# A change to a kernel

A Trainium2 kernel in raw Bass. Each change is traced through the code before it is run; then its result is given, and at the end why.

## The inputs

From the reference program:

~~~python
kernel_name = 'mk_vit_tower_cls_d1_tok_img1024_r4_3e3c8e'
~~~

The reference program's inputs, by name, type and shape:

~~~text
x: float32 [16, 3, 96, 96]
cls_tok: float32 [1, 1, 256]
L0_tok_W: float32 [768, 256]
L0_attn_slope_rate: float32 [8, 1, 1]
L0_attn_qkvu_w: float32 [1024, 256]
L0_attn_qkvu_b: float32 [1024]
L0_attn_out_w: float32 [256, 256]
L0_attn_out_b: float32 [256]
L0_attn_theta: float32 [8, 1, 32]
L0_ffn_w1: float32 [1024, 256]
L0_ffn_b1: float32 [1024]
L0_ffn_w2: float32 [256, 1024]
L0_ffn_b2: float32 [256]
~~~

## The kernel

This version passes the check below. Parts that the changes do not touch are left out, as marked.

~~~python
from contextlib import ExitStack
import concourse.bass as bass
from concourse import mybir
F32 = mybir.dt.float32
F32R = mybir.dt.float32r
BF16 = mybir.dt.bfloat16
ALU = mybir.AluOpType
ACT = mybir.ActivationFunctionType
AX_X = mybir.AxisListType.X
P = 128
B = 16
IMG, PATCH, CH = 96, 16, 3
GRID = IMG // PATCH
N = GRID * GRID + 1
T = B * N
TT = (T + P - 1) // P
TP = TT * P
TX = (B - 2) * N + P
D = 256
KD = D // P
KF = CH * PATCH * PATCH // P
H, DH = 8, 32
F = 1024
FT = F // P
HB = B // 2
HN = HB * N
PAIRS = HB // 2
QP = 2
QUARTERS = 2 * PAIRS // QP
QN = 2 * QP * N
TILE_QUARTER = [(min(P * (i + 1), T) - 1) // QN for i in range(TT)]
NA = H // 2
LN_EPS, RMS_EPS, Q_EPS = 1e-5, 1e-6, 1e-8
MAGIC = 1.5 * 2.0 ** 23
TWO_PI = (6.28125, 1.9350051879882812e-3, 3.0198e-07)
PI_SAFE = 3.1415925
C_QKVU, C_B1, C_B2, C_THETA = 0, 4 * KD, 4 * KD + FT, 5 * KD + FT
N_COLS = 6 * KD + FT
R_SLOPE, R_VB, R_OB, R_CLS = 0, H, H + D, H + 2 * D
N_ROW = H + 3 * D
S_ID, S_RAMP, S_TRIL, S_CLS = 0, P, P + N, P + 2 * N
N_CONST = P + 2 * N + TT
CONSTS = 12
W_CHUNKS = 3
ACC_BANKS, ACC_BANKS_LATE = (0, 1, 4, 5, 6, 7), (0, 1)
B_TR, B_OUT, B_SCORE = 2, 2, 4
FFN1_BANK = [4, 0, 6, 2]
def tok(i):
    return min(P, T - P * i)
def vit_block(nc, patches, w_tok, w_qkvu, w_out, w1, w2, cols, row, consts, out):
    ctx = ExitStack()
    with ctx:
        def sb(name, shape, dt=F32):
            return ctx.enter_context(nc.sbuf_tensor(name, shape, dt))
        def sem(name):
            return ctx.enter_context(nc.semaphore(name))
# ... lines 57 to 85 left out
        rotT = sb("rotT", [P, 2, NA, T])
# ... lines 87 to 92 left out
        wo = sb("wo", [P, KD, D])
        hb = sb("hb", [P, TT, D])
        rms = sb("rms", [P, TT])
        rrms = sb("rrms", [P, TT])
        w1s = sb("w1s", [P, FT, D])
        w1q = sb("w1q", [P, FT, D], BF16)
        w2s = sb("w2s", [P, KD, F])
        w2q = sb("w2q", [P, KD, F], BF16)
        wmax = sb("wmax", [P, FT + KD])
        wscale = sb("wscale", [P, FT + KD])
        winv = sb("winv", [P, FT + KD])
        mxh = sb("mxh", [P, TT])
        mx1 = sb("mx1", [P, TT])
        gm = sb("gm", [P, 2, 2])
        sc = sb("sc", [P, 2, 2])
        hmx = sb("hmx", [P, FT])
        deq = sb("deq", [P, 4, FT + KD])
        q1 = sb("q1", [P, KD, T], BF16)
        stats2 = sb("stats2", [P, TT, 6])
        mv2 = sb("mv2", [P, TT, 2])
        veps2 = sb("veps2", [P, TT])
        rstd2 = sb("rstd2", [P, TT])
        h2, xn2 = sb("h2", [P, TT, D]), xn
        wT = wq[:, :, :].rearrange("p k f -> p (k f)").bitcast(BF16)
        w1T = wT[:, 0:KD * F].rearrange("p (k f) -> p k f", k=KD)
        w2T = wT[:, KD * F:2 * KD * F].rearrange("p (t d) -> p t d", t=FT)
        xflat = xraw[:, :, :, :].rearrange("p a b c -> p (a b c)")
        xh = xflat[:, 0:2 * KD * T].rearrange("p (s t) -> p s t", t=T)
        hT = rotT[:, :, :, :].rearrange("p a b t -> p (a b) t")
        q2 = rot[:, :, :, :, :].rearrange("p a b c t -> p (a b c t)").bitcast(BF16).rearrange("p (f t) -> p f t", t=T)
        res = y
        ps = ctx.enter_context(nc.psum_tensor("ps", [P, 8, 512], F32))
# ... lines 125 to 137 left out
        acc_read_dve, acc_read_act = sem("acc_read_dve"), sem("acc_read_act")
# ... lines 139 to 141 left out
        v_odd_in = [sem(f"v_odd_in{hf}") for hf in range(2)]
        rot_done = sem("rot_done")
        rotT_in = [[sem(f"rotT_in{x}{hf}") for hf in range(2)] for x in range(2)]
        score_done, em_done, pv_done = sem("score_done"), sem("em_done"), sem("pv_done")
        y_done, sq_done = sem("y_done"), sem("sq_done")
        hb_done = sem("hb_done")
        rrms_done = sem("rrms_done")
        ln2_stat, ln2_mv, ln2_veps, ln2_rstd = sem("ln2_stat"), sem("ln2_mv"), sem("ln2_veps"), sem("ln2_rstd")
        mxh_done, mx1_step = sem("mxh_done"), sem("mx1_step")
        xn2_done = sem("xn2_done")
        ident_done, wmax_done, wscale_done = sem("ident_done"), sem("wmax_done"), sem("wscale_done")
        deq_step = sem("deq_step")
        winv_done, wround_done, wquant_done = sem("winv_done"), sem("wround_done"), sem("wquant_done")
        mx_done, gmax_done, scale_step = sem("mx_done"), sem("gmax_done"), sem("scale_step")
        q1_round, q1_done = sem("q1_round"), sem("q1_done")
        ffn1_done, hT_done, hmax_done = sem("ffn1_done"), sem("hT_done"), sem("hmax_done")
        inv_done = sem("inv_done")
        deq1_done, deq2_done = sem("deq1_done"), sem("deq2_done")
        q2_round_act, q2_round_dve, q2_round_pool = sem("q2_round_act"), sem("q2_round_dve"), sem("q2_round_pool")
        q2_done = sem("q2_done")
        resb_done = sem("resb_done")
        ffn2_done, res_done, stored = sem("ffn2_done"), sem("res_done"), sem("stored")
        block = ctx.enter_context(nc.Block())
        acc_order = [("tok", i) for i in range(TT)]
        acc_order += [(x, 0, m) for x in "qk" for m in range(KD)]
        acc_order += [("v", 0, p) for p in range(PAIRS)] + [("q", 1, m) for m in range(KD)] + [("u", 0, 0)]
        n_early = len(acc_order)
        acc_order += [("u", 0, 1), ("k", 1, 0), ("k", 1, 1)] + [("v", 1, p) for p in range(PAIRS)] + [("ssq", 0)]
        acc_order += [("u", 1, m) for m in range(KD)] + [("out", 0), ("wT", 0), ("ssq", 1), ("out", 1), ("wT", 1)]
        acc_order += [("ln2", 0), ("wT", 2), ("ln2", 1), ("ssq", 2), ("out", 2)]
        n_late = len(acc_order)
        last_bank = {("wT", 3): 4, ("ssq", 3): 6, ("out", 3): 5, ("out", 4): 7,
                     ("ln2", 2): 0, ("ln2", 3): 2, ("ln2", 4): 3}
        acc_order += list(last_bank)
        by_act = ("q", "k", "u", "wT", "ln2")
        banks = [ACC_BANKS[n % 6] if n < n_early else ACC_BANKS_LATE[n % 2] if n < n_late else last_bank[what]
                 for n, what in enumerate(acc_order)]
        def acc_bank(*what):
            return banks[acc_order.index(what)]
        def acc_ready(*what):
            return acc_order.index(what) + 1
        def acc_read(n):
            act = acc_order[n][0] in by_act
            return (acc_read_act if act else acc_read_dve,
                    sum((a[0] in by_act) == act for a in acc_order[:n + 1]))
        def read_value(*what):
            return acc_read(acc_order.index(what))[1]
        def last_in_bank(bank, before):
            return max(n for n in range(before) if banks[n] == bank)
        def ssq_tiles(g):
            return range(g, g + 1) if g < 3 else range(3, TT)
        def quarter_view(ap, qt):
            return ap[:, :, qt * QN:(qt + 1) * QN].rearrange("q k (p e n) -> q k p e n", e=2, n=N)
        def rounding_f(ft):
            return ft % 2 == 1
        def rounding_pool(ft):
            return ft in (4, 6)
        @block.sync
        def _(sp):
            kc = KF // W_CHUNKS
            for c in range(W_CHUNKS):
                cut = slice(c * kc, (c + 1) * kc)
                sp.dma_start(wtok[:, cut, :], w_tok[:, cut, :]).then_inc(wtok_in[c], 16)
                sp.dma_start(xraw[:, 0, cut, :], patches[0][:, cut, :]).then_inc(x0_in[c], 16)
            for i in range(1, TT):
                sp.dma_start(xraw[:, i, :, :], patches[i]).then_inc(x_in[i], 16)
                if 1 < i < 2 + KD:
                    sp.dma_start(wq[:, i - 2, :], w_qkvu[:, i - 2, :]).then_inc(wq_in[i - 2], 16)
            sp.dma_start(w1s[:, :, :], w1).then_inc(w1_in, 16)
            sp.dma_start(wo[:, :, :], w_out).then_inc(wo_in, 16)
            sp.dma_start(w2s[:, :, :], w2).then_inc(w2_in, 16)
            for hf in range(2):
                for x in range(2):
                    sp.wait_ge(rot_done, 4 * hf + 2 * x + 2)
                    for c in range(2):
                        sp.dma_start(rotT[:, x, c::2, hf * HN:(hf + 1) * HN],
                                     rot[64 * c:64 * c + 64, x, :, :, :]).then_inc(rotT_in[x][hf], 16)
                sp.wait_ge(acc_read_dve, read_value("v", hf, PAIRS - 1))
                cut = slice(hf * PAIRS, (hf + 1) * PAIRS)
                sp.dma_start(v_odd[64:P, cut, :], v[N:N + 64, cut, :]).then_inc(v_odd_in[hf], 16)
            for m in range(KD):
                for hf in range(2):
                    cut = slice(hf * HN, (hf + 1) * HN)
                    sp.wait_ge(res_done, 2 * m + hf + 1)
                    sp.dma_start(out[m][:, cut], res[:, m, cut]).then_inc(stored, 16)
            sp.wait_ge(stored, 16 * 2 * KD)
        @block.gpsimd
        def _(pool):
            nc.gpsimd.memset(filler[:, :], 1.0).then_inc(filler_set, 1)
            pool.dma_start(vec[:, :], cols).then_inc(small_in, 16)
            pool.dma_start(cst[:, :], consts).then_inc(small_in, 16)
            pool.dma_start(rowb[:, :], row.partition_broadcast(P)).then_inc(row_in, 16)
            nc.gpsimd.memset(ones[:, :], 1.0).then_inc(consts_set, 1)
            nc.gpsimd.memset(magic[:, :], MAGIC).then_inc(consts_set, 1)
            nc.gpsimd.memset(minus_magic[:, :], -MAGIC).then_inc(consts_set, 1)
            nc.gpsimd.memset(half_pi[:, :], PI_SAFE / 2).then_inc(consts_set, 1)
            nc.gpsimd.memset(minus_half[:, :], -0.5).then_inc(consts_set, 1)
            nc.gpsimd.memset(mxh[:, TT - 1:TT], -3e38).then_inc(consts_set, 1)
            nc.gpsimd.memset(mv2[:, TT - 1, :], 0.0).then_inc(consts_set, 1)
            nc.gpsimd.memset(veps2[:, TT - 1:TT], 1.0).then_inc(consts_set, 1)
            for k in range(KD):
                nc.gpsimd.memset(sq[:, k, T:TP], 0.0).then_inc(consts_set, 1)
            for xt in (xT_hi, xT_lo):
                nc.gpsimd.memset(xt[:, :, T:TX].bitcast(F32), 0.0).then_inc(consts_set, 1)
            pool.wait_ge(consts_set, CONSTS)
            pool.wait_ge(row_in, 16)
            def inv_sqrt(dst, src, n):
                return nc.gpsimd.tensor_tensor(dst, src, minus_half[0:n, 0:dst.shape[1]], ALU.pow)
            def wq_low(c):
                k, cut = c // 2, slice(c % 2 * 2 * D, (c % 2 + 1) * 2 * D)
                pool.wait_ge(wq_hi_done, k + 1)
                nc.gpsimd.tensor_tensor(wq_lo[:, k, cut], wq[:, k, cut], wq_hi[:, k, cut].bitcast(F32),
                                        ALU.subtract).then_inc(wq_lo_pool, 1)
            for i in range(TT):
                pool.wait_ge(ln1_veps, i + 1)
                inv_sqrt(rstd[0:tok(i), i:i + 1], veps[0:tok(i), i:i + 1], tok(i)).then_inc(ln1_rstd, 1)
                if 1 <= i < 3:
                    wq_low(i - 1)
            for i in range(TT):
                pool.wait_ge(h_ready, i + 1)
                nc.gpsimd.tensor_tensor(hb[0:tok(i), i, :], h[0:tok(i), i, :], rowb[0:tok(i), R_OB:R_OB + D],
                                        ALU.add).then_inc(hb_done, 1)
            def scale_weights(a):
                pool.wait_ge(winv_done, a + 1)
                for j in range((0, FT)[a], (FT, FT + KD)[a]):
                    src = w1s[:, j, :] if a == 0 else w2s[:, j - FT, :]
                    nc.gpsimd.tensor_scalar(src, src, winv[:, j:j + 1], MAGIC, ALU.mult, ALU.add).then_inc(wround_done, 1)
            def rms_scale(g):
                tiles = ssq_tiles(g)
                pool.wait_ge(acc_read_dve, read_value("ssq", g))
                inv_sqrt(rrms[:, tiles.start:tiles.stop], rms[:, tiles.start:tiles.stop], P).then_inc(rrms_done, 1)
            def ln2_scale(lo, hi):
                pool.wait_ge(ln2_veps, hi)
                inv_sqrt(rstd2[:, lo:hi], veps2[:, lo:hi], P).then_inc(ln2_rstd, 1)
            scale_weights(0)
            scale_weights(1)
# ... lines 278 to 285 left out
            def largest(a):
                pool.wait_ge(mx_done, a + 1)
                nc.gpsimd.partition_all_reduce(gm[:, a, 1:2], gm[:, a, 0:1], P,
                                               bass.bass_isa.ReduceOp.max).then_inc(gmax_done, 1)
            deq_n = [0]
            def dequant(a):
                cut, b = ((slice(0, FT), vec[:, C_B1:C_B1 + FT]), (slice(FT, FT + KD), vec[:, C_B2:C_B2 + KD]))[a]
                def then(ins):
                    deq_n[0] += 1
                    ins.then_inc(deq_step, 1)
                    pool.wait_ge(deq_step, deq_n[0])
                pool.wait_ge(inv_done, a + 1)
                then(nc.gpsimd.tensor_scalar(deq[:, 0, cut], wscale[:, cut], sc[:, a, 0:1], None, ALU.mult))
                then(nc.gpsimd.tensor_scalar(deq[:, 1, cut], winv[:, cut], sc[:, a, 1:2], None, ALU.mult))
                then(nc.gpsimd.tensor_tensor(deq[:, 2, cut], b, deq[:, 1, cut], ALU.mult))
                then(nc.gpsimd.tensor_scalar(deq[:, 2, cut], deq[:, 2, cut], MAGIC, MAGIC, ALU.add, ALU.subtract))
                nc.gpsimd.tensor_tensor(deq[:, 3, cut], deq[:, 2, cut], deq[:, 0, cut], ALU.mult)\
                    .then_inc((deq1_done, deq2_done)[a], 1)
            largest(0)
            dequant(0)
            largest(1)
            pool.wait_ge(inv_done, 2)
            for ft in range(FT):
                if rounding_pool(ft):
                    nc.gpsimd.tensor_scalar(hT[:, ft, :], hT[:, ft, :], sc[:, 1, 1:2], MAGIC, ALU.mult,
                                            ALU.add).then_inc(q2_round_pool, 1)
            dequant(1)
        @block.scalar
        def _(act):
            def high(dst, src):
                return nc.scalar.activation(dst, src, ACT.Copy)
            def xT_high(i):
                act.wait_ge(xnT_done, i + 1)
                act.wait_ge(consts_set, CONSTS)
                high(xT_hi[:, :, P * i:P * i + tok(i)],
                     ps[:, B_TR + i % 2, 0:2 * P].rearrange("p (k t) -> p k t", k=KD)[:, :, 0:tok(i)])\
                    .then_inc(xT_hi_done, 1)
            nc.scalar.preload_act_table(ACT.Exp)
            act.wait_ge(consts_set, CONSTS)
            act.wait_ge(small_in, 32)
            act.wait_ge(row_in, 16)
            for hd in range(H):
                nc.scalar.activation(mask[:, hd % 2, hd // 2, :], cst[:, S_TRIL:S_TRIL + N], ACT.Exp,
                                     scale=rowb[:, R_SLOPE + hd:R_SLOPE + hd + 1]).then_inc(mask_done, 1)
            act.wait_ge(ang_ready, 1)
            nc.scalar.activation(trig[:, 0, :, :], ang[:, 2, :, :], ACT.Sin, bias=half_pi[:, :],
                                 scale=-1.0).then_inc(trig_done, 1)
            nc.scalar.activation(trig[:, 1, :, :], ang[:, 1, :, :], ACT.Sin).then_inc(trig_done, 1)
            def wq_high(k):
                act.wait_ge(wq_in[k], 16)
                high(wq_hi[:, k, :], wq[:, k, :]).then_inc(wq_hi_done, 1)
            wq_high(0)
# ... lines 338 to 341 left out
            def silu(x, hf, m):
                act.wait_ge(acc_filled, acc_ready("qk"[x], hf, m))
                if hf:
                    act.wait_ge(rot_done, 2 * (x + 1))
                col = C_QKVU + 2 * x + m
                nc.scalar.activation(act_qk[:, x, m, :], ps[:, acc_bank("qk"[x], hf, m), 0:HN], ACT.Silu,
                                     bias=vec[:, col:col + 1]).then_inc(acc_read_act, 1)
            def gate(hf):
                for m in range(KD):
                    act.wait_ge(acc_filled, acc_ready("u", hf, m))
                    col = C_QKVU + 3 * KD + m
                    nc.scalar.activation(u[:, m, hf * HN:(hf + 1) * HN], ps[:, acc_bank("u", hf, m), 0:HN], ACT.Identity,
                                         bias=vec[:, col:col + 1]).then_inc(acc_read_act, 1)
            def squares(qt):
                for e in range(2):
                    act.wait_ge(y_done, 2 * qt + e + 1)
                    nc.scalar.activation(quarter_view(sq, qt)[:, :, :, e, :],
                                         ps[:, B_OUT + e, 0:KD * QP * N].rearrange("q (k p n) -> q k p n", k=KD, n=N),
                                         ACT.Square).then_inc(sq_done, 1)
            def weights_round(a):
                src, dst = ((w1s, w1q), (w2s, w2q))[a]
                rows = (FT // 2, KD // 2)[a]
                for c in range(2):
                    act.wait_ge(wround_done, a * FT + (c + 1) * rows)
                    cut = slice(c * rows, (c + 1) * rows)
                    nc.scalar.activation(dst[:, cut, :], src[:, cut, :], ACT.Identity,
                                         bias=minus_magic[:, :]).then_inc(wquant_done, 1)
            def weights_T(j):
                act.wait_ge(acc_filled, acc_ready("wT", j))
                src = ps_bf[:, acc_bank("wT", j), :]
                if j < KD:
                    nc.scalar.activation(w1T[:, j, :], src, ACT.Copy).then_inc(acc_read_act, 1)
                else:
                    c = j - KD
                    nc.scalar.activation(w2T[:, 4 * c:4 * c + 4, :], src.rearrange("p (t d) -> p t d", d=D),
                                         ACT.Copy).then_inc(acc_read_act, 1)
            def xh_out(i):
                act.wait_ge(acc_filled, acc_ready("ln2", i))
                nc.scalar.activation(xh[:, :, P * i:P * i + tok(i)],
                                     ps[:, acc_bank("ln2", i), :].rearrange("p (s t) -> p s t", t=P)[:, :, 0:tok(i)],
                                     ACT.Copy).then_inc(acc_read_act, 1)
            silu(0, 0, 0)
            xT_high(3)
# ... lines 385 to 396 left out
            squares(1)
            gate(1)
            weights_T(0)
            weights_T(1)
            xh_out(0)
            squares(2)
            weights_T(2)
            xh_out(1)
            squares(3)
            weights_T(3)
            xh_out(2)
            xh_out(3)
            xh_out(4)
            act.wait_ge(deq1_done, 1)
            for ft in range(FT):
                act.wait_ge(ffn1_done, ft + 1)
                b0 = FFN1_BANK[ft % 4]
                nc.scalar.activation(hT[:, ft, :].rearrange("p (a t) -> p a t", a=2), ps[:, b0:b0 + 2, 0:HN], ACT.Relu,
                                     bias=deq[:, 3, ft:ft + 1], scale=deq[:, 0, ft:ft + 1]).then_inc(hT_done, 1)
            act.wait_ge(inv_done, 2)
            act.wait_ge(hmax_done, FT)
            for ft in range(FT):
                if rounding_f(ft):
                    nc.scalar.activation(hT[:, ft, :], hT[:, ft, :], ACT.Identity, bias=magic[:, :],
                                         scale=sc[:, 1, 1:2]).then_inc(q2_round_act, 1)
            act.wait_ge(deq2_done, 1)
            for m in range(KD):
                nc.scalar.activation(xh[:, KD + m, :], xh[:, KD + m, :], ACT.Identity,
                                     bias=deq[:, 3, FT + m:FT + m + 1]).then_inc(resb_done, 1)
        @block.vector
        def _(dve):
            V = nc.vector
            def low(dst, src, hi):
                return V.tensor_tensor(dst, src, hi.bitcast(F32), ALU.subtract)
            def ln1_stats(i):
                n = tok(i)
                dve.wait_ge(acc_filled, acc_ready("tok", i))
                V.scalar_tensor_tensor(out=h[0:n, i, :], in0=rowb[0:n, R_CLS:R_CLS + D],
                                       scalar=cst[0:n, S_CLS + i:S_CLS + i + 1], in1=ps[0:n, acc_bank("tok", i), 0:D],
                                       op0=ALU.mult, op1=ALU.add).then_inc(acc_read_dve, 1)
                dve.wait_ge(h_ready, i + 1)
                V.bn_stats(stats[0:n, i, :], h[0:n, i, :]).then_inc(ln1_stat, 1)
                dve.wait_ge(ln1_stat, i + 1)
                V.bn_aggr(mv[0:n, i, :], stats[0:n, i, :]).then_inc(ln1_mv, 1)
                dve.wait_ge(ln1_mv, i + 1)
                V.tensor_scalar_add(veps[0:n, i:i + 1], mv[0:n, i, 1:2], LN_EPS).then_inc(ln1_veps, 1)
            def ln1_apply(i):
                n = tok(i)
                dve.wait_ge(ln1_rstd, i + 1)
                V.tensor_scalar(xn[0:n, i, :], h[0:n, i, :], mv[0:n, i, 0:1], rstd[0:n, i:i + 1],
                                ALU.subtract, ALU.mult).then_inc(xn_done, 1)
            def xT_low(i):
                dve.wait_ge(xT_hi_done, i + 1)
                low(xT_lo[:, :, P * i:P * i + tok(i)],
                    ps[:, B_TR + i % 2, 0:2 * P].rearrange("p (k t) -> p k t", k=KD)[:, :, 0:tok(i)],
                    xT_hi[:, :, P * i:P * i + tok(i)]).then_inc(xT_lo_done, 1)
            ang_n = [0]
            def ang_then(ins):
                ang_n[0] += 1
                ins.then_inc(ang_step, 1)
                dve.wait_ge(ang_step, ang_n[0])
            a, r, k = ang[:, 0, :, :], ang[:, 1, :, :], ang[:, 3, :, :]
            def angles_turns():
                dve.wait_ge(small_in, 32)
                for t in range(KD):
                    ang_then(V.tensor_scalar(ang[:, 0, t, :], cst[:, S_RAMP:S_RAMP + N],
                                             vec[:, C_THETA + t:C_THETA + t + 1], None, ALU.mult))
                ang_then(V.tensor_scalar(k, a, 1.0 / 6.283185307179586, MAGIC, ALU.mult, ALU.add))
                ang_then(V.tensor_scalar_sub(k, k, MAGIC))
            def angles_reduce():
                src = a
                for part in TWO_PI:
                    ang_then(V.scalar_tensor_tensor(out=r, in0=k, scalar=-part, in1=src, op0=ALU.mult, op1=ALU.add))
                    src = r
            def angles_end():
                ang_then(V.tensor_scalar(r, r, -PI_SAFE, PI_SAFE, ALU.max, ALU.min))
                V.scalar_tensor_tensor(out=ang[:, 2, :, :], in0=r, scalar=-1.0, in1=r, op0=ALU.mult,
                                       op1=ALU.max).then_inc(ang_ready, 1)
            def wq_low(c):
                k, cut = c // 2, slice(c % 2 * 2 * D, (c % 2 + 1) * 2 * D)
                dve.wait_ge(wq_hi_done, k + 1)
                low(wq_lo[:, k, cut], wq[:, k, cut], wq_hi[:, k, cut]).then_inc(wq_lo_dve, 1)
            def weight_max(a, lo, hi):
                src, first = ((w1s, 0), (w2s, FT))[a]
                dve.wait_ge((w1_in, w2_in)[a], 16)
                V.tensor_reduce(wmax[:, first + lo:first + hi], src[:, lo:hi, :], AX_X, ALU.max,
                                apply_absolute_value=True).then_inc(wmax_done, 1)
            def weight_scales(a):
                cut = (slice(0, FT), slice(FT, FT + KD))[a]
                dve.wait_ge(wmax_done, (2, 3)[a])
                V.tensor_scalar(wscale[:, cut], wmax[:, cut], Q_EPS, 1.0 / 127.0, ALU.max, ALU.mult)\
                    .then_inc(wscale_done, 1)
                dve.wait_ge(wscale_done, a + 1)
                V.reciprocal(winv[:, cut], wscale[:, cut]).then_inc(winv_done, 1)
            angles_turns()
            dve.wait_ge(row_in, 16)
# ... lines 493 to 517 left out
            def values(hf, p):
                dve.wait_ge(acc_filled, acc_ready("v", hf, p))
                V.tensor_tensor(v[:, hf * PAIRS + p, :], ps[:, acc_bank("v", hf, p), 0:D], rowb[:, R_VB:R_VB + D],
                                ALU.add).then_inc(acc_read_dve, 1)
# ... lines 522 to 531 left out
            def gated(qt):
                dve.wait_ge(pv_done, (qt + 1) * QP)
                dve.wait_ge(acc_read_act, read_value("u", qt * QN // HN, 1))
                for e in range(2):
                    V.tensor_tensor(quarter_view(y, qt)[:, :, :, e, :],
                                    ps[:, B_OUT + e, 0:KD * QP * N].rearrange("q (k p n) -> q k p n", k=KD, n=N),
                                    quarter_view(u, qt)[:, :, :, e, :], ALU.mult).then_inc(y_done, 1)
            def rms_stat(g):
                tiles = ssq_tiles(g)
                dve.wait_ge(acc_filled, acc_ready("ssq", g))
                V.tensor_scalar(rms[:, tiles.start:tiles.stop], ps[:, acc_bank("ssq", g), 0:len(tiles)], 1.0 / D,
                                RMS_EPS, ALU.mult, ALU.add).then_inc(acc_read_dve, 1)
            def residual(i):
                n = tok(i)
                dve.wait_ge(acc_filled, acc_ready("out", i))
                dve.wait_ge(rrms_done, min(i, 3) + 1)
                dve.wait_ge(hb_done, i + 1)
                V.scalar_tensor_tensor(out=h2[0:n, i, :], in0=ps[0:n, acc_bank("out", i), 0:D],
                                       scalar=rrms[0:n, i:i + 1], in1=hb[0:n, i, :],
                                       op0=ALU.mult, op1=ALU.add).then_inc(acc_read_dve, 1)
            def ln2_stats(*tiles):
                dve.wait_ge(consts_set, CONSTS)
                for i in tiles:
                    dve.wait_ge(acc_read_dve, read_value("out", i))
                    V.bn_stats(stats2[0:tok(i), i, :], h2[0:tok(i), i, :]).then_inc(ln2_stat, 1)
                for i in tiles:
                    dve.wait_ge(ln2_stat, i + 1)
                    V.bn_aggr(mv2[0:tok(i), i, :], stats2[0:tok(i), i, :]).then_inc(ln2_mv, 1)
                for i in tiles:
                    dve.wait_ge(ln2_mv, i + 1)
                    V.tensor_scalar_add(veps2[0:tok(i), i:i + 1], mv2[0:tok(i), i, 1:2], LN_EPS).then_inc(ln2_veps, 1)
            def ln2_max(*tiles):
                for i in tiles:
                    V.reduce_max(mxh[0:tok(i), i:i + 1], h2[0:tok(i), i, :], AX_X).then_inc(mxh_done, 1)
            def ln2_apply(i):
                n = tok(i)
                dve.wait_ge(ln2_rstd, min(i, 3) + 1)
                V.tensor_scalar(xn2[0:n, i, :], h2[0:n, i, :], mv2[0:n, i, 0:1], rstd2[0:n, i:i + 1],
                                ALU.subtract, ALU.mult).then_inc(xn2_done, 1)
            rotate(0, 0)
            xT_low(3)
# ... lines 573 to 602 left out
            mask_scores(6)
            ln2_apply(1)
            gated(2)
            mask_scores(7)
            rms_stat(2)
            residual(2)
            ln2_stats(2)
            gated(3)
            ln2_max(2)
            ln2_apply(2)
            rms_stat(3)
            residual(3)
            residual(4)
            ln2_stats(3, 4)
            ln2_max(3, 4)
            ln2_apply(3)
            ln2_apply(4)
            steps = [0]
            def then(ins):
                steps[0] += 1
                ins.then_inc(scale_step, 1)
                dve.wait_ge(scale_step, steps[0])
            def act_scale(a):
                dve.wait_ge(gmax_done, a + 1)
                then(V.tensor_scalar(sc[:, a, 0:1], gm[:, a, 1:2], Q_EPS, 1.0 / 255.0, ALU.max, ALU.mult))
                V.reciprocal(sc[:, a, 1:2], sc[:, a, 0:1]).then_inc(inv_done, 1)
                dve.wait_ge(inv_done, a + 1)
            dve.wait_ge(mxh_done, TT)
            V.tensor_tensor(mx1[:, :], mxh[:, :], mv2[:, :, 0], ALU.subtract).then_inc(mx1_step, 1)
            dve.wait_ge(mx1_step, 1)
            V.tensor_tensor(mx1[:, :], mx1[:, :], rstd2[:, :], ALU.mult).then_inc(mx1_step, 1)
            dve.wait_ge(mx1_step, 2)
            V.reduce_max(gm[:, 0, 0:1], mx1[:, :], AX_X).then_inc(mx_done, 1)
            act_scale(0)
            dve.wait_ge(acc_read_act, read_value("ln2", TT - 1))
            for hf in range(2):
                cut = slice(hf * HN, (hf + 1) * HN)
                V.tensor_scalar(xh[:, 0:KD, cut], xh[:, 0:KD, cut], sc[:, 0, 1:2], MAGIC, ALU.mult,
                                ALU.add).then_inc(q1_round, 1)
                dve.wait_ge(q1_round, hf + 1)
                V.tensor_scalar(q1[:, :, cut], xh[:, 0:KD, cut], MAGIC, 0.0, ALU.subtract,
                                ALU.max).then_inc(q1_done, 1)
            for ft in range(FT):
                dve.wait_ge(hT_done, ft + 1)
                V.reduce_max(hmx[:, ft:ft + 1], hT[:, ft, :], AX_X).then_inc(hmax_done, 1)
            dve.wait_ge(hmax_done, FT)
            V.reduce_max(gm[:, 1, 0:1], hmx[:, :], AX_X).then_inc(mx_done, 1)
            act_scale(1)
            def round_own(ft):
                V.tensor_scalar(hT[:, ft, :], hT[:, ft, :], sc[:, 1, 1:2], MAGIC, ALU.mult,
                                ALU.add).then_inc(q2_round_dve, 1)
            def by_vector(ft):
                return not rounding_f(ft) and not rounding_pool(ft)
            round_own(0)
            for ft in range(FT):
                nxt = ft + 1
                if by_vector(nxt) and nxt < FT:
                    round_own(nxt)
                engine = rounding_f if rounding_f(ft) else rounding_pool if rounding_pool(ft) else by_vector
                seen = {rounding_f: q2_round_act, rounding_pool: q2_round_pool, by_vector: q2_round_dve}[engine]
                dve.wait_ge(seen, sum(map(engine, range(ft + 1))))
                V.tensor_scalar_sub(q2[:, ft, :], hT[:, ft, :], MAGIC).then_inc(q2_done, 1)
            for m in range(KD):
                dve.wait_ge(ffn2_done, m + 1)
                dve.wait_ge(deq2_done, 1)
                dve.wait_ge(resb_done, m + 1)
                for hf in range(2):
                    cut = slice(hf * HN, (hf + 1) * HN)
                    V.scalar_tensor_tensor(out=res[:, m, cut], in0=ps[:, 2 * m + hf, 0:HN],
                                           scalar=deq[:, 0, FT + m:FT + m + 1], in1=xh[:, KD + m, cut],
                                           op0=ALU.mult, op1=ALU.add).then_inc(res_done, 1)
        @block.tensor
        def _(pe):
            def acc_slot_free(*what):
                n = acc_order.index(what)
                if banks[n] in banks[:n]:
                    pe.wait_ge(*acc_read(last_in_bank(banks[n], n)))
                if n >= n_late and banks[n] >= B_SCORE:
                    pe.wait_ge(em_done, 2 * PAIRS)
                elif n >= n_late and banks[n] >= B_OUT:
                    pe.wait_ge(sq_done, 2 * QUARTERS)
            def keep_warm(bank, n):
                for _ in range(n):
                    nc.tensor.matmul(ps[:, bank, :], filler[:, 0:P], filler[:, :], start=True, stop=True)
            def split_product(out_, pairs):
                terms = [(l[a], r[b]) for l, r in pairs for a, b in ((0, 0), (0, 1), (1, 0))]
                for n, (l, r) in enumerate(terms):
                    last = nc.tensor.matmul(out_, l, r, start=n == 0, stop=n == len(terms) - 1)
                return last
            def embed(i):
# ... lines 693 to 696 left out
                for k in range(KF):
# ... lines 698 to 701 left out
                    last = nc.tensor.matmul(ps[0:n, acc_bank("tok", i), 0:D], xraw[:, i, k, 0:n], wtok[:, k, :],
                                            start=k == 0, stop=k == KF - 1)
                last.then_inc(acc_filled, 1)
            def transpose_ln1(i):
                pe.wait_ge(xn_done, i + 1)
                if i >= 2:
                    pe.wait_ge(xT_lo_done, i - 1)
                for k in range(KD):
                    last = nc.tensor.transpose(ps[:, B_TR + i % 2, k * P:k * P + tok(i)],
                                               xn[0:tok(i), i, k * P:(k + 1) * P], ident[0:tok(i), 0:tok(i)])
                last.then_inc(xnT_done, 1)
            def channel_proj(name, hf, m):
                acc_slot_free(name, hf, m)
                col = "qkvu".index(name) * D + m * P
                split_product(ps[:, acc_bank(name, hf, m), 0:HN],
                              [((wq_hi[:, k, col:col + P], wq_lo[:, k, col:col + P]),
                                (xT_hi[:, k, hf * HN:(hf + 1) * HN], xT_lo[:, k, hf * HN:(hf + 1) * HN]))
                               for k in range(KD)]).then_inc(acc_filled, 1)
            def value_proj(hf, p):
                acc_slot_free("v", hf, p)
                first = (hf * HB + 2 * p) * N
                split_product(ps[:, acc_bank("v", hf, p), 0:D],
                              [((xT_hi[:, k, first:first + P], xT_lo[:, k, first:first + P]),
                                (wq_hi[:, k, 2 * D:3 * D], wq_lo[:, k, 2 * D:3 * D]))
                               for k in range(KD)]).then_inc(acc_filled, 1)
            def scores(p):
# ... lines 728 to 736 left out
                for a in range(NA):
                    for e in range(2):
                        b = 2 * p + e
                        for c in range(2):
                            rows = slice(64 * c, 64 * c + 64)
                            last = nc.tensor.matmul(ps[64 * e:64 * e + N, B_SCORE + 2 * (p % 2) + c, a * N:(a + 1) * N],
                                                    rotT[rows, 1, a, b * N:(b + 1) * N],
                                                    rotT[rows, 0, a, b * N:(b + 1) * N], start=True, stop=True)
                last.then_inc(score_done, 1)
            def mix(p):
                hf, qt, q = p // PAIRS, p // QP, p % QP
                if p == 0:
                    pe.wait_ge(xT_lo_done, TT)
                elif q == 0:
                    pe.wait_ge(y_done, 2 * qt)
                    pe.wait_ge(sq_done, 2 * qt)
                pe.wait_ge(em_done, p + 1)
                if p % PAIRS == 0:
                    pe.wait_ge(v_odd_in[hf], 16)
                for hd in range(H):
                    for e in range(2):
                        col = (hd // 4) * QP * N + q * N
                        last = nc.tensor.matmul(ps[32 * (hd % 4):32 * (hd % 4) + 32, B_OUT + e, col:col + N],
                                                (v, v_odd)[e][64 * e:64 * e + N, p, DH * hd:DH * (hd + 1)],
                                                em[64 * e:64 * e + N, p % 2, hd % 2, hd // 2, :],
                                                start=True, stop=True)
                last.then_inc(pv_done, 1)
            def sum_squares(g):
                acc_slot_free("ssq", g)
                tiles = ssq_tiles(g)
                pe.wait_ge(sq_done, 2 * (TILE_QUARTER[tiles[-1]] + 1))
                for i in tiles:
                    for k in range(KD):
                        last = nc.tensor.matmul(ps[:, acc_bank("ssq", g), i - g:i - g + 1],
                                                sq[:, k, P * i:P * (i + 1)], ones[:, :],
                                                start=k == 0, stop=k == KD - 1)
                last.then_inc(acc_filled, 1)
            def out_proj(i):
                acc_slot_free("out", i)
                pe.wait_ge(y_done, 2 * (TILE_QUARTER[i] + 1))
                pe.wait_ge(wo_in, 16)
                for k in range(KD):
                    last = nc.tensor.matmul(ps[0:tok(i), acc_bank("out", i), 0:D], y[:, k, P * i:P * i + tok(i)],
                                            wo[:, k, :], start=k == 0, stop=k == KD - 1)
                last.then_inc(acc_filled, 1)
            def transpose_weights(j):
                acc_slot_free("wT", j)
                pe.wait_ge(wquant_done, 2 * (1 + j // KD))
                pe.wait_ge(ident_done, 1)
                for n in range(8):
                    if j < KD:
                        src = w1q[:, n, j * P:(j + 1) * P]
                    else:
                        ft = 4 * (j - KD) + n // 2
                        src = w2q[:, n % 2, ft * P:(ft + 1) * P]
                    last = nc.tensor.transpose(ps_bf[:, acc_bank("wT", j), n * P:(n + 1) * P], src, ident_bf[:, :])
                last.then_inc(acc_filled, 1)
            def transpose_ln2(i):
                acc_slot_free("ln2", i)
                pe.wait_ge(xn2_done, i + 1)
                for s in range(2 * KD):
                    src = (xn2, h2)[s // KD]
                    last = nc.tensor.transpose(ps[:, acc_bank("ln2", i), s * P:s * P + tok(i)],
                                               src[0:tok(i), i, (s % KD) * P:(s % KD + 1) * P],
                                               ident[0:tok(i), 0:tok(i)])
                last.then_inc(acc_filled, 1)
            pe.wait_ge(filler_set, 1)
            keep_warm(B_TR, 5)
# ... lines 805 to 852 left out
            scores(5)
            out_proj(1)
            transpose_weights(1)
            mix(4)
            scores(6)
            transpose_ln2(0)
            mix(5)
            transpose_weights(2)
            scores(7)
            transpose_ln2(1)
            sum_squares(2)
            out_proj(2)
            mix(6)
            mix(7)
            transpose_weights(3)
            sum_squares(3)
            out_proj(3)
            out_proj(4)
            transpose_ln2(2)
            pe.wait_ge(acc_read_dve, read_value("out", 2))
            keep_warm(1, 9)
            transpose_ln2(3)
            transpose_ln2(4)
            keep_warm(1, 6)
            for ft in range(FT):
                if ft < 4:
                    for bank in (FFN1_BANK[ft], FFN1_BANK[ft] + 1):
                        pe.wait_ge(*acc_read(last_in_bank(bank, len(acc_order))))
                else:
                    pe.wait_ge(hT_done, ft - 3)
                for hf in range(2):
                    if ft == 0:
                        pe.wait_ge(q1_done, hf + 1)
                    for k in range(KD):
                        last = nc.tensor.matmul(ps[:, FFN1_BANK[ft % 4] + hf, 0:HN], w1T[:, k, ft * P:(ft + 1) * P],
                                                q1[:, k, hf * HN:(hf + 1) * HN], start=k == 0, stop=k == KD - 1)
                last.then_inc(ffn1_done, 1)
            pe.wait_ge(hT_done, 5)
            keep_warm(4, 14)
            pe.wait_ge(hT_done, FT)
            pe.wait_ge(acc_read_act, read_value("wT", 2 * KD - 1))
            for ft in range(FT):
                pe.wait_ge(q2_done, ft + 1)
                for m in range(KD):
                    for hf in range(2):
                        last = nc.tensor.matmul(ps[:, 2 * m + hf, 0:HN], w2T[:, ft, m * P:(m + 1) * P],
                                                q2[:, ft, hf * HN:(hf + 1) * HN], start=ft == 0, stop=ft == FT - 1)
                    if ft == FT - 1:
                        last.then_inc(ffn2_done, 1)
_ARGS = ["patches", "w_tok", "w_qkvu", "w_out", "w1", "w2", "cols", "row", "consts"]
def kernel(x, cls_tok, L0_tok_W, L0_attn_slope_rate, L0_attn_qkvu_w, L0_attn_qkvu_b, L0_attn_out_w, L0_attn_out_b,
           L0_attn_theta, L0_ffn_w1, L0_ffn_b1, L0_ffn_w2, L0_ffn_b2):
    import numpy as np
    import concourse.bacc as bacc
    from concourse.bass_utils import run_bass_kernel_spmd
    def tiles(a, n):
        return np.ascontiguousarray(np.asarray(a).reshape(n, P, -1).transpose(1, 0, 2))
    x = np.asarray(x)
    pt = x.reshape(B, CH, GRID, PATCH, GRID, PATCH).transpose(0, 1, 3, 5, 2, 4).reshape(B, N - 1, KF * P)
    full = np.zeros((TP, KF * P), x.dtype)
    full[:T].reshape(B, N, KF * P)[:, 1:] = pt
    patches = np.ascontiguousarray(full.reshape(TT, P, KF, P).transpose(0, 3, 2, 1))
    def col(a):
        return np.asarray(a).reshape(-1, P).T
    consts = np.zeros((P, N_CONST), np.float32)
    consts[:, S_ID:S_ID + P] = np.eye(P)
    consts[:, S_RAMP:S_RAMP + N] = np.arange(N)
    for e in range(2):
        consts[64 * e:64 * e + N, S_TRIL:S_TRIL + N] = np.triu(np.ones((N, N)))
    token = np.arange(TP).reshape(TT, P).T
    consts[:, S_CLS:S_CLS + TT] = (token % N == 0) & (token < T)
    arrays = {
        "patches": patches,
        "w_tok": tiles(L0_tok_W, KF),
        "w_qkvu": tiles(np.asarray(L0_attn_qkvu_w).T, KD),
        "w_out": tiles(np.asarray(L0_attn_out_w).T, KD),
        "w1": tiles(L0_ffn_w1, FT),
        "w2": tiles(L0_ffn_w2, KD),
        "cols": np.ascontiguousarray(np.concatenate([col(L0_attn_qkvu_b), col(L0_ffn_b1), col(L0_ffn_b2),
                                                     col(L0_attn_theta)], axis=1)),
        "row": np.concatenate([np.asarray(L0_attn_slope_rate).reshape(H), np.asarray(L0_attn_qkvu_b)[2 * D:3 * D],
                               np.asarray(L0_attn_out_b), np.asarray(cls_tok).reshape(D)]),
        "consts": consts,
    }
    nc = bacc.Bacc("TRN2", target_bir_lowering=False, num_devices=1)
    aps = {n: nc.dram_tensor(n, arrays[n].shape, mybir.dt.from_np(arrays[n].dtype), kind="ExternalInput").ap()
           for n in _ARGS}
    out = nc.dram_tensor("out", (KD, P, T), F32, kind="ExternalOutput").ap()
    vit_block(nc, **aps, out=out)
    r = run_bass_kernel_spmd(nc, [arrays], core_ids=[0])
    got = r.results[0]["out"]
    return np.ascontiguousarray(got.reshape(D, B, N).transpose(1, 2, 0))
~~~

## The check

Each version is built for the chip and then run in the instruction-level simulator with its race detector on. The run must end, and the outputs must be finite and agree with the reference within bounds. A version can fail by a data race, a semaphore race, a deadlock, NaN or inf, wrong values, a read of memory that it has not written, or a refusal by the build. The simulator fills memory that was never written with NaN and refuses most reads of bytes that still belong to an earlier tile. The race detector takes semaphore waits and drains, with what follows from them, as order. Queue order serves between TensorE's matmuls and transposes, except in the row-tile case below; on another engine it does not order a compute instruction's write after an earlier compute instruction's read, whatever the distance. It also counts as data races, when nothing orders them, two engines on one PSUM bank and 32-partition quadrant, reads included; two matmuls from different row tiles of one tiling mode into one bank and quadrant; and two Pool instructions in which different Q7 cores both read or both write the same 16 partitions, the cores being counted from each operand's start partition. A wait on an engine's compute instruction covers its earlier compute instructions. Most reads of SBUF or PSUM bytes last written under another tensor's name are refused, padding included.

## Change 1, to the kernel above

~~~diff
--- before.py
+++ after.py
@@ -6,7 +6,7 @@
 BF16 = mybir.dt.bfloat16
 ALU = mybir.AluOpType
 ACT = mybir.ActivationFunctionType
-AX_X = mybir.AxisListType.X
+AX_X, AX_XY = mybir.AxisListType.X, mybir.AxisListType.XY
 P = 128
 B = 16
 IMG, PATCH, CH = 96, 16, 3
@@ -105,7 +105,7 @@
         mx1 = sb("mx1", [P, TT])
         gm = sb("gm", [P, 2, 2])
         sc = sb("sc", [P, 2, 2])
-        hmx = sb("hmx", [P, FT])
+        hmx = sb("hmx", [P, 2, FT])
         deq = sb("deq", [P, 4, FT + KD])
         q1 = sb("q1", [P, KD, T], BF16)
         stats2 = sb("stats2", [P, TT, 6])
@@ -154,12 +154,12 @@
         winv_done, wround_done, wquant_done = sem("winv_done"), sem("wround_done"), sem("wquant_done")
         mx_done, gmax_done, scale_step = sem("mx_done"), sem("gmax_done"), sem("scale_step")
         q1_round, q1_done = sem("q1_round"), sem("q1_done")
-        ffn1_done, hT_done, hmax_done = sem("ffn1_done"), sem("hT_done"), sem("hmax_done")
+        ffn1_done, hT_done, hmax_done, hmx_done = sem("ffn1_done"), sem("hT_done"), sem("hmax_done"), sem("hmx_done")
         inv_done = sem("inv_done")
         deq1_done, deq2_done = sem("deq1_done"), sem("deq2_done")
         q2_round_act, q2_round_dve, q2_round_pool = sem("q2_round_act"), sem("q2_round_dve"), sem("q2_round_pool")
         q2_done = sem("q2_done")
-        resb_done = sem("resb_done")
+        resb_act, resb_pool = sem("resb_act"), sem("resb_pool")
         ffn2_done, res_done, stored = sem("ffn2_done"), sem("res_done"), sem("stored")
         block = ctx.enter_context(nc.Block())
         acc_order = [("tok", i) for i in range(TT)]
@@ -305,11 +305,16 @@
             dequant(0)
             largest(1)
             pool.wait_ge(inv_done, 2)
+            dequant(1)
             for ft in range(FT):
                 if rounding_pool(ft):
+                    pool.wait_ge(hT_done, ft + 1)
                     nc.gpsimd.tensor_scalar(hT[:, ft, :], hT[:, ft, :], sc[:, 1, 1:2], MAGIC, ALU.mult,
                                             ALU.add).then_inc(q2_round_pool, 1)
-            dequant(1)
+            pool.wait_ge(deq2_done, 1)
+            pool.wait_ge(acc_read_act, read_value("ln2", TT - 1))
+            nc.gpsimd.tensor_scalar(xh[:, KD + 1, :], xh[:, KD + 1, :], deq[:, 3, FT + 1:FT + 2], 1.0, ALU.add,
+                                    ALU.mult).then_inc(resb_pool, 1)
         @block.scalar
         def _(act):
             def high(dst, src):
@@ -409,20 +414,19 @@
             xh_out(4)
             act.wait_ge(deq1_done, 1)
             for ft in range(FT):
-                act.wait_ge(ffn1_done, ft + 1)
+                act.wait_ge(hmax_done, ft + 1)
                 b0 = FFN1_BANK[ft % 4]
                 nc.scalar.activation(hT[:, ft, :].rearrange("p (a t) -> p a t", a=2), ps[:, b0:b0 + 2, 0:HN], ACT.Relu,
                                      bias=deq[:, 3, ft:ft + 1], scale=deq[:, 0, ft:ft + 1]).then_inc(hT_done, 1)
             act.wait_ge(inv_done, 2)
-            act.wait_ge(hmax_done, FT)
             for ft in range(FT):
                 if rounding_f(ft):
+                    act.wait_ge(hT_done, ft + 1)
                     nc.scalar.activation(hT[:, ft, :], hT[:, ft, :], ACT.Identity, bias=magic[:, :],
                                          scale=sc[:, 1, 1:2]).then_inc(q2_round_act, 1)
             act.wait_ge(deq2_done, 1)
-            for m in range(KD):
-                nc.scalar.activation(xh[:, KD + m, :], xh[:, KD + m, :], ACT.Identity,
-                                     bias=deq[:, 3, FT + m:FT + m + 1]).then_inc(resb_done, 1)
+            nc.scalar.activation(xh[:, KD, :], xh[:, KD, :], ACT.Identity,
+                                 bias=deq[:, 3, FT:FT + 1]).then_inc(resb_act, 1)
         @block.vector
         def _(dve):
             V = nc.vector
@@ -615,8 +619,15 @@
             residual(4)
             ln2_stats(3, 4)
             ln2_max(3, 4)
+            dve.wait_ge(ln2_rstd, 4)
+            dve.wait_ge(mxh_done, TT)
+            V.tensor_tensor(mx1[:, :], mxh[:, :], mv2[:, :, 0], ALU.subtract).then_inc(mx1_step, 1)
             ln2_apply(3)
+            dve.wait_ge(mx1_step, 1)
+            V.tensor_tensor(mx1[:, :], mx1[:, :], rstd2[:, :], ALU.mult).then_inc(mx1_step, 1)
             ln2_apply(4)
+            dve.wait_ge(mx1_step, 2)
+            V.reduce_max(gm[:, 0, 0:1], mx1[:, :], AX_X).then_inc(mx_done, 1)
             steps = [0]
             def then(ins):
                 steps[0] += 1
@@ -627,47 +638,55 @@
                 then(V.tensor_scalar(sc[:, a, 0:1], gm[:, a, 1:2], Q_EPS, 1.0 / 255.0, ALU.max, ALU.mult))
                 V.reciprocal(sc[:, a, 1:2], sc[:, a, 0:1]).then_inc(inv_done, 1)
                 dve.wait_ge(inv_done, a + 1)
-            dve.wait_ge(mxh_done, TT)
-            V.tensor_tensor(mx1[:, :], mxh[:, :], mv2[:, :, 0], ALU.subtract).then_inc(mx1_step, 1)
-            dve.wait_ge(mx1_step, 1)
-            V.tensor_tensor(mx1[:, :], mx1[:, :], rstd2[:, :], ALU.mult).then_inc(mx1_step, 1)
-            dve.wait_ge(mx1_step, 2)
-            V.reduce_max(gm[:, 0, 0:1], mx1[:, :], AX_X).then_inc(mx_done, 1)
             act_scale(0)
-            dve.wait_ge(acc_read_act, read_value("ln2", TT - 1))
             for hf in range(2):
+                dve.wait_ge(acc_read_act, read_value("ln2", (2, TT - 1)[hf]))
                 cut = slice(hf * HN, (hf + 1) * HN)
                 V.tensor_scalar(xh[:, 0:KD, cut], xh[:, 0:KD, cut], sc[:, 0, 1:2], MAGIC, ALU.mult,
                                 ALU.add).then_inc(q1_round, 1)
                 dve.wait_ge(q1_round, hf + 1)
                 V.tensor_scalar(q1[:, :, cut], xh[:, 0:KD, cut], MAGIC, 0.0, ALU.subtract,
                                 ALU.max).then_inc(q1_done, 1)
+            def hidden_max(ft):
+                dve.wait_ge(hmax_done, ft + 1)
+                V.tensor_scalar(hmx[:, 1, ft:ft + 1], hmx[:, 0, ft:ft + 1], deq[:, 0, ft:ft + 1],
+                                deq[:, 3, ft:ft + 1], ALU.mult, ALU.add).then_inc(hmx_done, 1)
             for ft in range(FT):
+                dve.wait_ge(ffn1_done, ft + 1)
+                b0 = FFN1_BANK[ft % 4]
+                V.tensor_reduce(hmx[:, 0, ft:ft + 1], ps[:, b0:b0 + 2, 0:HN], AX_XY, ALU.max).then_inc(hmax_done, 1)
+                if ft == 0:
+                    dve.wait_ge(deq1_done, 1)
+                else:
+                    hidden_max(ft - 1)
+            hidden_max(FT - 1)
+            dve.wait_ge(hmx_done, FT)
+            V.reduce_max(gm[:, 1, 0:1], hmx[:, 1, :], AX_X).then_inc(mx_done, 1)
+            act_scale(1)
+            def round_own(ft, cut=slice(0, T)):
                 dve.wait_ge(hT_done, ft + 1)
-                V.reduce_max(hmx[:, ft:ft + 1], hT[:, ft, :], AX_X).then_inc(hmax_done, 1)
-            dve.wait_ge(hmax_done, FT)
-            V.reduce_max(gm[:, 1, 0:1], hmx[:, :], AX_X).then_inc(mx_done, 1)
-            act_scale(1)
-            def round_own(ft):
-                V.tensor_scalar(hT[:, ft, :], hT[:, ft, :], sc[:, 1, 1:2], MAGIC, ALU.mult,
+                V.tensor_scalar(hT[:, ft, cut], hT[:, ft, cut], sc[:, 1, 1:2], MAGIC, ALU.mult,
                                 ALU.add).then_inc(q2_round_dve, 1)
-            def by_vector(ft):
-                return not rounding_f(ft) and not rounding_pool(ft)
-            round_own(0)
-            for ft in range(FT):
-                nxt = ft + 1
-                if by_vector(nxt) and nxt < FT:
-                    round_own(nxt)
-                engine = rounding_f if rounding_f(ft) else rounding_pool if rounding_pool(ft) else by_vector
-                seen = {rounding_f: q2_round_act, rounding_pool: q2_round_pool, by_vector: q2_round_dve}[engine]
-                dve.wait_ge(seen, sum(map(engine, range(ft + 1))))
+            halves = [slice(0, HN), slice(HN, T)]
+            for cut in halves:
+                round_own(0, cut)
+            for hf, cut in enumerate(halves):
+                dve.wait_ge(q2_round_dve, hf + 1)
+                V.tensor_scalar_sub(q2[:, 0, cut], hT[:, 0, cut], MAGIC).then_inc(q2_done, 1)
+            round_own(2)
+            for ft in range(1, FT):
+                if rounding_f(ft):
+                    dve.wait_ge(q2_round_act, (ft + 1) // 2)
+                elif rounding_pool(ft):
+                    dve.wait_ge(q2_round_pool, ft // 2 - 1)
+                else:
+                    dve.wait_ge(q2_round_dve, 3)
                 V.tensor_scalar_sub(q2[:, ft, :], hT[:, ft, :], MAGIC).then_inc(q2_done, 1)
+            dve.wait_ge(deq2_done, 1)
             for m in range(KD):
-                dve.wait_ge(ffn2_done, m + 1)
-                dve.wait_ge(deq2_done, 1)
-                dve.wait_ge(resb_done, m + 1)
-                for hf in range(2):
-                    cut = slice(hf * HN, (hf + 1) * HN)
+                dve.wait_ge((resb_act, resb_pool)[m], 1)
+                for hf, cut in enumerate(halves):
+                    dve.wait_ge(ffn2_done, 2 * m + hf + 1)
                     V.scalar_tensor_tensor(out=res[:, m, cut], in0=ps[:, 2 * m + hf, 0:HN],
                                            scalar=deq[:, 0, FT + m:FT + m + 1], in1=xh[:, KD + m, cut],
                                            op0=ALU.mult, op1=ALU.add).then_inc(res_done, 1)
@@ -865,11 +884,12 @@
             mix(6)
             mix(7)
             transpose_weights(3)
+            pe.wait_ge(acc_read_dve, read_value("out", 2))
+            keep_warm(1, 5)
             sum_squares(3)
             out_proj(3)
             out_proj(4)
             transpose_ln2(2)
-            pe.wait_ge(acc_read_dve, read_value("out", 2))
             keep_warm(1, 9)
             transpose_ln2(3)
             transpose_ln2(4)
@@ -891,14 +911,22 @@
             keep_warm(4, 14)
             pe.wait_ge(hT_done, FT)
             pe.wait_ge(acc_read_act, read_value("wT", 2 * KD - 1))
-            for ft in range(FT):
-                pe.wait_ge(q2_done, ft + 1)
+            def add_hidden(ft, m, hf):
+                pe.wait_ge(q2_done, hf + 1 if ft == 0 else ft + 2)
+                return nc.tensor.matmul(ps[:, 2 * m + hf, 0:HN], w2T[:, ft, m * P:(m + 1) * P],
+                                        q2[:, ft, hf * HN:(hf + 1) * HN], start=ft == 0, stop=ft == FT - 1)
+            for hf in range(2):
+                for m in range(KD):
+                    add_hidden(0, m, hf)
+            for ft in range(1, FT - 3):
                 for m in range(KD):
                     for hf in range(2):
-                        last = nc.tensor.matmul(ps[:, 2 * m + hf, 0:HN], w2T[:, ft, m * P:(m + 1) * P],
-                                                q2[:, ft, hf * HN:(hf + 1) * HN], start=ft == 0, stop=ft == FT - 1)
-                    if ft == FT - 1:
-                        last.then_inc(ffn2_done, 1)
+                        add_hidden(ft, m, hf)
+            for m in range(KD):
+                for hf in range(2):
+                    for ft in range(FT - 3, FT):
+                        last = add_hidden(ft, m, hf)
+                    last.then_inc(ffn2_done, 1)
 _ARGS = ["patches", "w_tok", "w_qkvu", "w_out", "w1", "w2", "cols", "row", "consts"]
 def kernel(x, cls_tok, L0_tok_W, L0_attn_slope_rate, L0_attn_qkvu_w, L0_attn_qkvu_b, L0_attn_out_w, L0_attn_out_b,
            L0_attn_theta, L0_ffn_w1, L0_ffn_b1, L0_ffn_w2, L0_ffn_b2):
~~~

### Trace

**Step 1. Hunks in order.**
- `AX_XY` is added beside `AX_X`.
- `hmx` grows from `[P, FT]` to `[P, 2, FT]`.
- Semaphores: `hmx_done`, `resb_act` and `resb_pool` are new, and `resb_done` goes.
- Pool: `dequant(1)` moves ahead of the rounding of `hT` 4 and 6, which gains `hT_done` waits. Pool also adds the bias to `xh[:, KD + 1, :]`.
- ACT: the Relu waits on `hmax_done` instead of `ffn1_done`. The `hmax_done, FT` wait goes, `hT_done` waits appear before rounding, and only `xh[:, KD, :]` stays here.
- DVE: the three `mx1` instructions move up, interleaved with `ln2_apply(3)` and `ln2_apply(4)`. `q1` halves wait separately. The hidden max comes from PSUM. Tile 0 of `q2` is cut in halves. The result waits on `ffn2_done` 2m+hf+1.
- PE: five `keep_warm` matmuls on bank 1 move in before `sum_squares(3)`, with the wait. The second FFN product is reordered.

**Step 2. Is `mx1` complete when it moves up?** `ln2_stats(3, 4)` finishes its `ln2_mv` waits and raises `ln2_veps` to 5. That releases Pool's last `ln2_scale`. `ln2_apply(3)` already used `min(3, 3) + 1 = 4` as the count that covers `rstd2` columns 3 and 4. `mxh_done` reaches 5 with `ln2_max(3, 4)`. The padding rows of column 4 come from the Pool memsets, under the `consts_set` wait inside `ln2_stats`. The in-place multiply waits `mx1_step` 1 and the reduction waits 2. The applies in between write `xn2` only. This block is ordered.

**Step 3. Can the `q1` halves start early?** T=592 and HN=296. Half 0 covers columns 0..295, which lie in tiles 0, 1 and 2 (0..383). The wait is `read_value("ln2", 2)`. ACT's issue order is `xh_out(1)`, `weights_T(3)`, `xh_out(2)`, `xh_out(3)`, `xh_out(4)`, the same as the ACT entries of `acc_order`, so the count names the right instruction. `xh_out(3)` writes from column 384, disjoint from half 0. Half 1 waits for tile 4. PE waits `q1_done` hf+1 at ft 0, and its bank wait on `("wT", 3)` covers the writes of `w1T`.

**Step 4. Is the new PSUM reduction legal, and does it collide?** The operand `ps[:, b0:b0 + 2, 0:HN]` is `[128, 2, 296]`, one PSUM input, output one fp32 per partition in SBUF. VectorE may read PSUM, and argument order follows `weight_max`. Existing `AX_X` reductions into `[P, 1]` show the same shape convention.
For ft=0 (banks 4,5): PE increments `ffn1_done` 1, DVE reduces and increments `hmax_done` 1, then ACT reads. So ACT and DVE never share these banks at once. For ft=1, DVE reads 0,1 while ACT reads 4,5. For ft=4, PE waits `hT_done` 1, which follows ACT's read, which follows DVE's. For ft=7 (banks 2,3), PE waited `hT_done` 4. `keep_warm(4, 14)` waits `hT_done` 5, and the remaining readers use 0,1,6,7,2,3. The rule in the Trainium skill's PSUM page, separation by bank and quadrant, holds.

**Step 5. Does the hidden max give the same number?** `hidden_max(ft)` computes max(psum)·deq0+deq3 after `hmax_done` ft+1. `deq1_done` is waited at ft=0 before the first use. deq0 is `wscale` times `sc`, both floored by `Q_EPS`, so positive; the affine map is monotonic. Relu is missing, but the global maximum is floored by `Q_EPS`, so dropping zeros alters nothing when any hidden value is positive, and is negligible otherwise. Two roundings against ACT's fused one is an ulp matter. `hmx_done` counts 8 before the last reduction of `hmx[:, 1, :]`, every column of which is written.

**Step 6. `hT` without the old `hmax_done` wait.** The scale can now be ready before `hT` is complete. Every rounding therefore has a wait on `hT_done`: ACT waits ft+1 for 1,3,5,7; Pool waits 5 and 7; DVE waits 1 and 3. DVE no longer reads `hT` for the max, so the removed wait guarded nothing that remains. The first write of `hT` over `rotT` now relies on `hmax_done`, and DVE passed `ffn1_done` before it, so PE's score reads are behind it.

**Step 7. Rounding counts.** ACT: `(ft + 1) // 2` gives 1,2,3,4 for 1,3,5,7. Pool: `ft // 2 - 1` gives 1,2 for 4,6. DVE: two halves of tile 0 give 1,2 and `round_own(2)` gives 3. `q2_done` gets 2 for tile 0, then 3..9. PE waits hf+1 for ft 0, then ft+2: 3 at ft=1 and 9 at ft=7. They match.

**Step 8. FFN2 groups.** ft=0 opens banks 0,2 (hf 0), then 1,3, each with `start`. `hT_done` 8 before that clears the FFN1 readers of banks 0..3. ft 1..4 accumulate, then 5,6,7 per (m,hf), with `stop` at 7. One group per bank, so no `start` clears another's bits. `ffn2_done` rises 1..4 in m, hf order, as DVE expects with 2m+hf+1, and DVE reads bank 2m+hf while PE is in later banks.

**Step 9. Pool tail.** `dequant(1)` writes columns 8..9 of `deq`, while ACT may still read columns 0..7: disjoint. `largest(1)` precedes it, and its own steps wait on `deq_step`. The new bias add waits `deq2_done` for Pool's own write and `acc_read_act` for the `xh` writes. Operands are SBUF fp32, one pointer scalar and one immediate, the form already used there. (x+b)·1 equals the bias add. DVE's in-place `q1` work touches sections 0:KD only. ACT's own `xh[:, KD, :]` is behind `inv_done` 2, which follows DVE's wait on `acc_read_act`. DVE waits `resb_act` for m=0 and `resb_pool` for m=1.

**Step 10. Does the earlier `keep_warm` hang or overwrite?** Counting entries: n_early=16, n_late=36, `("out", 2)` is 35, so bank 1 and the last user there. The wait on its DVE read needs `gated(2)` (mix 5), `mask_scores(7)`, `rms_stat(2)` and Pool's rms scale, all fed by PE work issued earlier. The printed DVE order puts `residual(2)` before `gated(3)`. No cycle appears. The previous ACT reader of bank 1, `("ln2", 1)`, was waited by `out_proj(2)`. `keep_warm(1, 9)` remains behind the moved wait in program order. The left-out Pool lines (278 to 285) are unchanged.

**Step 11. Tail liveness and space.** Pool raises `deq2_done` before waiting for `hT_done`; ACT completes `hT` without needing Pool beyond `deq1_done`; DVE then gets every count. `hmx` grows by 32 bytes and there are two more semaphores net, both small.

**Step 12. Weighing.** No fault emerged. The riskiest new access is DVE's two-bank PSUM reduction beside ACT and PE; `act.wait_ge(hmax_done, ft + 1)` together with `pe.wait_ge(hT_done, ft - 3)` closes it. The forecast is a pass, with residual doubt over the builder's treatment of the XY reduction.

Verdict before the run: it passes the check (chance of passing: 90 in 100).

### Result

The version passed the check.

## Why change 1 passed

A near version failed with a data race:

~~~text
RaceCondition: Single-core race (core 0)
READ(rotT) without proper synchronization with prior op WRITE(rotT) which is Activation instruction #56, but this READ is only synchronized with Activation instructions through #54.
Prior Instruction I-313 : ACT Activation wait:S[hmax_done]>=6 out=[dt.float32@rotT_set+2960:[[4736, 128], [1, 592]]] in=[dt.float32@ps_set:[[4096, 128], [512, 2], [1, 296]], dt.float32@deq_set+35:[[40, 128], [1, 1]], dt.float32@deq_set+5:[[40, 128], [1, 1]], 0] func=ActivationFunctionType.Relu  update:S[hT_done]++1
[cut]
~~~

From that version to this one:

~~~diff
--- before.py
+++ after.py
@@ -312,4 +312,5 @@
                     nc.gpsimd.tensor_scalar(hT[:, ft, :], hT[:, ft, :], sc[:, 1, 1:2], MAGIC, ALU.mult,
                                             ALU.add).then_inc(q2_round_pool, 1)
+            pool.wait_ge(deq2_done, 1)
             pool.wait_ge(acc_read_act, read_value("ln2", TT - 1))
             nc.gpsimd.tensor_scalar(xh[:, KD + 1, :], xh[:, KD + 1, :], deq[:, 3, FT + 1:FT + 2], 1.0, ALU.add,
@@ -421,4 +422,5 @@
             for ft in range(FT):
                 if rounding_f(ft):
+                    act.wait_ge(hT_done, ft + 1)
                     nc.scalar.activation(hT[:, ft, :], hT[:, ft, :], ACT.Identity, bias=magic[:, :],
                                          scale=sc[:, 1, 1:2]).then_inc(q2_round_act, 1)
~~~

The riskiest place is the in-place rounding of `hT`. Its scale now comes from PSUM maxima, so `inv_done` 2 can arrive while late Relus are unfinished. Before the change, DVE waited for every `hT_done` before the maximum, so `inv_done` and `hmax_done` both implied a complete `hT`. Now `act.wait_ge(hT_done, ft + 1)` keeps the order on ACT.

The near version lacked that line and `pool.wait_ge(deq2_done, 1)`. The message names a WRITE at `rotT_set+2960`, which is 5·592, with `wait:S[hmax_done]>=6`: the Relu of ft=5, Activation #56. Order reached only #54, the Relu of ft=3. This fits the indirect path: `inv_done` 2 follows DVE's wait for `ffn1_done` 8, and PE's ft=7 product waited `hT_done` 4. The reader is cut from the message; it is likely ACT's own rounding of ft=5, since the Pool and DVE roundings keep their waits in both versions.

The rule is the check's: waits and drains give order, and issue order on ACT does not stand in for completion here. The Pool wait orders a read of `deq[:, 3, FT + 1:FT + 2]` after Pool's own write. This message does not concern it, and removing it alone is not run.

On a chip. No chip run of this version is shown, and a pass in the simulator leaves that open.

The trace in hindsight. The forecast was right. Step 6 decided it: every rounding has a wait on `hT_done`, and ACT waits 2, 4, 6, 8. Step 6 also holds the one false phrase: "the removed wait guarded nothing that remains". The old `hmax_done, FT` wait, like `inv_done`, also implied all eight Relu writes before ACT's in-place rounding; that need remains and the new waits carry it. Step 2, on Pool's last `ln2_scale`, and step 10, on `mask_scores(7)` and left-out Pool lines, rested partly on unprinted code. The pass settles, for the simulator, the doubt over the `AX_XY` reduction and the absence of a cycle at the earlier `keep_warm`.

To carry over. When a reduction moves from a buffer to its source in PSUM, recount which writes of that buffer the scale's semaphore still implies, and check that each in-place reader, on the writer's own engine too, is ordered after the other writes by a wait or a drain.
